# Rule-transformed token embeddings, attention and top-two gated expert layers

A Trainium2 kernel in raw Bass, and a series of changes to it. Each change is traced through the code, then its result is given.

The kernel gathers table rows per token into `etok`, sorts the tokens by rule into tiles of 64 rows with a scatter to `emb_sorted`, multiplies each tile by its rule's matrix on the tensor engine, and stores the results to `y_sorted`, from which `bring` gathers them back into `hbuf` by the same `pos`. A software pipeline over batches `b` and sixteen steps `k` then runs layer norm, attention and a top-two gated expert layer, with auxiliary steps listed by `aux_at` in one order that the tensor, scalar, vector and Pool engines follow. For these steps the tensor engine writes PSUM banks chosen by `place_of`, and before such a bank is used again `drained` waits for the semaphore that its last reader raises. The scalar and vector engines empty the banks, Pool issues the indirect transfers and folds partial sums into `hbuf`, and the sync queue moves stacked operands and outputs. Ordering between engines is by explicit semaphores, with one `y_loaded` count per batch and one `e_got` count per eight chunks.

## The inputs

The reference program's inputs, by name, type and shape:

~~~text
x: int32 [8, 512]
L0_tok_base_embeddings: float32 [8000, 64]
L0_tok_rule_transform: float32 [100, 64, 64]
L0_tok_token_rules: int32 [8000]
L0_attn_Q: float32 [8, 32, 64]
L0_attn_K: float32 [8, 32, 64]
L0_attn_VO: float32 [8, 64, 64]
L0_ffn_Wg: float32 [64, 8]
L0_ffn_bg: float32 [8]
L0_ffn_bias: float32 [8]
L0_ffn_W1: float32 [8, 64, 128]
L0_ffn_b1: float32 [8, 128]
L0_ffn_W2: float32 [8, 128, 64]
L0_ffn_b2: float32 [8, 64]
~~~

## The kernel

This version passes the check below. Parts that the changes do not touch are left out, as marked.

~~~python
from contextlib import ExitStack
from itertools import chain
import numpy as np
import concourse.bass as bass
from concourse import mybir
COPIES = 8
def shape_constants():
    p = np.arange(128)
    eye = np.eye(128)
    before = (p[:, None] < p[None, :]).astype(np.float64)
    ramp = np.broadcast_to(p[None, :], (128, 128))
    cols = np.stack([p, p + 128], axis=1)
    c = np.arange(8)
    earlier = np.broadcast_to((c[None, :] < c[:, None]).reshape(1, 64), (128, 64))
    copy = (p % COPIES)[:, None]
    return np.concatenate([eye, before, ramp, cols, earlier, copy], axis=1).astype(np.float32)
def packed_weights(Q, K, VO, Wg, bg, gbias, W1, b1, W2, b2):
    H, R, D = Q.shape
    NE, _, HID = W1.shape
    half = [m.reshape(2, H // 2 * R, D) for m in (Q, K)]
    wqk = np.concatenate([h.transpose(2, 0, 1).reshape(D, -1) for h in half], axis=1)
    w1 = W1.transpose(1, 0, 2).reshape(D, -1)
# ... lines 23 to 33 left out
def lm_tower_kernel(nc, ids_in, table, rules, weights, consts, out, dims):
    F32, F32R, BF16, I32 = mybir.dt.float32, mybir.dt.float32r, mybir.dt.bfloat16, mybir.dt.int32
    ALU, ACT, AX = mybir.AluOpType, mybir.ActivationFunctionType, mybir.AxisListType
    B, T, VOCAB, D, NR, H, R, NE, HID = dims
    ROW = table.shape[1]
    J = T // 128
    NC = B * J
    QC = 8
    NQ = NC // QC
    TS = 64
    SHIFT = 6
    GT = 512 // TS
    FIRST = 2 * J
    SPAN = ((0, FIRST), (FIRST, NC))
    NG = [-(-(NR + ((hi - lo) * 128 - 1) // TS) // GT) for lo, hi in SPAN]
    BASE = (0, NG[0])
    TOTAL = NG[0] + NG[1]
    PAIRS = [[g] if g + 1 == end else [g, g + 1] for base, n in zip(BASE, NG) for end in (base + n,)
             for g in range(base, base + n, 2)]
    NP0 = -(-NG[0] // 2)
    XNR, XAR = 2, 3
    NE_IN = 8
    AHEAD = 3
    WARM = 10
    NPAIR = H // 2
    EPS = 1e-5
    SC = 1.0 / float(D) ** 0.5
    NSTAY = 2 * NPAIR * D + NPAIR * D + NE * D + NE + NE // 2 + 3 * NE
    NLOAD = 4 * 128 + NE * HID
    LEAD = 12
    ctx = ExitStack()
    with ctx:
        def sb(name, shape, dt=F32):
            return ctx.enter_context(nc.sbuf_tensor(name, shape, dt))
        def sem(name):
            return ctx.enter_context(nc.semaphore(name))
        bank = [ctx.enter_context(nc.psum_tensor(f"bank{i}", [128, 512], F32)) for i in range(8)]
        emb_sorted = [nc.dram_tensor(f"emb_sorted{i}", (NG[i] * 512, D), F32, kind="Internal").ap() for i in range(2)]
        y_sorted = [nc.dram_tensor(f"y_sorted{i}", (NG[i] * 512, D), F32, kind="Internal").ap() for i in range(2)]
        NPROB = 4
# ... lines 74 to 121 left out
        vtmp = r_sb[:, NE * 512:NE * 512 + 16 * D].rearrange("p (i n) -> p i n", i=2)
        acc = r_sb[:, NE * 512 + 16 * D:NE * 512 + 32 * D].rearrange("p (i n) -> p i n", i=2)
        etok = ctxT[:].rearrange("p a q t -> p (a q t)")[:, 0:NC * ROW].rearrange("p (c e) -> p c e", e=ROW)
        ids = sb("ids", [128, 2, NC], I32)
        trow = sb("trow", [1, 2, 128], I32)
        e_in = sb("e_in", [128, NE_IN, 4 * D])
        y_out = sb("y_out", [TS, 4, GT * D])
        eT = sb("eT", [128, 2, 512])
        with ExitStack() as part:
            front = part.enter_context(nc.sbuf_tensor("front", [128, 4 * H * 512], F32))
            load = front[:, 0:NLOAD]
            wqk_f, w1_f = load[:, 0:512], load[:, 512:512 + NE * HID]
            zrow = front[:, NLOAD:NLOAD + 1280]
            def tb(name, shape, dt=F32):
                return part.enter_context(nc.sbuf_tensor(name, shape, dt))
# ... lines 137 to 149 left out
        with ExitStack() as part:
            qs = part.enter_context(nc.sbuf_tensor("qs", [97, 2, H, 512], F32R))
            ks = part.enter_context(nc.sbuf_tensor("ks", [97, 2, H, 512], F32R))
            prob = part.enter_context(nc.sbuf_tensor("prob", [128, NPROB, 2, 512], F32))
# ... lines 154 to 160 left out
        S = {n: sem(n) for n in names}
# ... lines 162 to 165 left out
        XT, PROJ, MT, RT, VO_STEPS = 4, (5, 6, 7, 8), (13, 5), 6, (9, 11, 13, 14)
        XT2, GATE, UP, DOWN, BACK = 7, 8, (9, 10, 11, 12, 13, 14, 15, 15), (12, 15, 15), (1, 2, 3, 4)
        LAST = B - 1
        HALF = J // 2
        HW = HALF * 128
        def tiles_of(f):
            return (0, J) if f < LAST else ((f - LAST) * HALF, (f - LAST + 1) * HALF)
        def pass_of(b, i):
            return b if b < LAST else LAST + i // HALF
        def last_stage(k):
            def up(f, experts):
                return [("up", f, e) for e in experts]
            def down(f, pairs=range(NE // 2)):
                return [("down", f, p) for p in pairs]
            def back(b, tiles):
                return [("back", b, j) for j in tiles]
            return {0: down(LAST - 3, (3,)),
# ... lines 183 to 187 left out
                    6: up(LAST - 2, (2, 3, 4)) + [("weigh", LAST - 2, 0), ("norm", LAST - 1, 0)],
                    7: up(LAST - 2, (5, 6, 7)) + [("pick", LAST - 2, 1)],
                    8: down(LAST - 2, (0, 1, 2)),
                    9: down(LAST - 2, (3,)) + [("xT2", LAST - 1, 0)] + back(LAST - 2, (0,)),
                    10: back(LAST - 2, (1, 2, 3)) + [("gate", LAST - 1, 0)],
                    11: up(LAST - 1, (0, 1, 2)) + [("pick", LAST - 1, 0)],
                    12: up(LAST - 1, (3, 4, 5)) + [("weigh", LAST - 1, 0)],
                    13: up(LAST - 1, (6, 7)) + [("rt", LAST, 0), ("vo", LAST, 0), ("vo", LAST, 1), ("pick", LAST - 1, 1)],
                    14: down(LAST - 1),
                    15: back(LAST - 1, (0, 1)) + [("norm", LAST, 0)]}[k]
        def ending():
            f = LAST
            return ([("back", f - 1, 2), ("xT2", f, 0), ("back", f - 1, 3), ("vo", f, 2), ("vo", f, 3), ("gate", f, 0), ("rt", f + 1, 0),
                     ("fold", f, 2), ("fold", f, 3)]
                    + [("up", f, e) for e in range(NE)] + [("norm", f + 1, 0)] + [("down", f, p) for p in range(NE // 2)]
                    + [("xT2", f + 1, 0), ("pick", f, 0), ("weigh", f, 0), ("pick", f, 1), ("back", f, 0), ("back", f, 1), ("gate", f + 1, 0)]
                    + [("up", f + 1, e) for e in range(NE)] + [("pick", f + 1, 0), ("weigh", f + 1, 0), ("pick", f + 1, 1)]
                    + [("down", f + 1, p) for p in range(NE // 2)]
                    + [("back", f, 2), ("fold", f, 2 + J), ("back", f, 3), ("fold", f, 3 + J)])
        R_AT = [(-1, 14), (-1, 15)] + [(0, g // 3) for g in range(18)]
        def x_at(nb):
            return {1: (0, 2), 2: (0, 13)}.get(nb, (nb - 2, XT))
        def proj_at(nb):
            return {1: ((0, 2), (0, 2), (0, 3), (0, 3)), 2: ((0, 14), (0, 14), (0, 15), (0, 15))}.get(
                nb, [(nb - 2, k) for k in PROJ])
        def aux_at(b, k):
            todo = []
            if b == LAST:
                return last_stage(k)
            if b == B:
                return [] if k else ending()
            if k == 0 and 0 <= b - 3 < B:
                todo.append(("down", b - 3, 3))
            if k == MT[1] and 0 <= b < B:
                todo.append(("mt", b, 1))
            if k in BACK and 0 <= b - 3 < B:
                todo.append(("back", b - 3, BACK.index(k)))
            todo += [("xT", nb, 0) for nb in range(B) if x_at(nb) == (b, k)]
            todo += [("proj", nb, i) for nb in range(B) for i in range(4) if proj_at(nb)[i] == (b, k)]
            if k == XT2 and 0 <= b - 2 < B:
                todo.append(("xT2", b - 2, 0))
            if k == RT and 0 <= b - 1 < B:
                todo.append(("rt", b - 1, 0))
            if k == GATE and 0 <= b - 2 < B:
                todo.append(("gate", b - 2, 0))
            if k == MT[0] and 0 <= b + 1 < B:
                todo.append(("mt", b + 1, 0))
            if k in VO_STEPS and 0 <= b - 1 < B:
                todo.append(("vo", b - 1, VO_STEPS.index(k)))
            if 0 <= b - 2 < B:
                todo += [("up", b - 2, e) for e in range(NE) if UP[e] == k]
                todo += [("down", b - 2, p) for p in range(3) if DOWN[p] == k]
            for g in range(TOTAL - BASE[1] + 1):
                if R_AT[g] == (b, k):
                    todo += [("rT", BASE[1] + g, 0)] if g < NG[1] else []
                    todo += [("rule", BASE[1] + g - 1, 0)] if g else []
            return todo
        order = [a for b in range(-2, B + 1) for k in range(16) for a in aux_at(b, k)
                 if a[0] not in ("norm", "pick", "weigh", "fold")]
        slot = {a: n for n, a in enumerate(order)}
        three, six = slot["up", LAST - 2, 2], slot["back", LAST - 1, 2]
        place_of = [6 + n % 2 if n < three else (6, 7, 4)[n % 3] if n < six else (6, 7, 4, 0, 1, 2)[n % 6]
                    for n in range(len(order))]
        def ring(a):
            return bank[place_of[slot[a]]]
        def drained(eng, a):
            here = place_of[slot[a]]
            users = [n for n in range(slot[a]) if place_of[n] == here]
            if not users:
                if here == 4:
                    eng.wait_ge(S["mx_done"], 32 * B)
                if here < 3:
                    eng.wait_ge(S["exp_done"], 32 * B)
                return
            n = users[-1]
            kind, b, i = order[n]
            if kind == "rT":
                eng.wait_ge(S["eT_ok"], b + 1)
            if kind == "rule":
                eng.wait_ge(S["y_ok"], b + 1)
            if kind == "mt":
                eng.wait_ge(S["negm_ready"], 2 * b + i + 1)
            if kind == "rt":
                eng.wait_ge(S["rsum_ready"], b + 1)
            if kind == "vo":
                eng.wait_ge(S["vo_used"], J * b + i + 1)
            if kind == "xT":
                eng.wait_ge(S["xs_ready"], b + 1)
            if kind == "proj":
                eng.wait_ge(S["qk_lo"], 4 * b + i + 1)
            if kind == "xT2":
                eng.wait_ge(S["xs2_ready"], b + 1)
            if kind == "gate":
                eng.wait_ge(S["gate_used"], b + 1)
            if kind == "up":
                eng.wait_ge(S["relu_done"], NE * b + i + 1)
            if kind == "down":
                eng.wait_ge(S["dn_ok"], NE // 2 * b + i + 1)
            if kind == "back":
                eng.wait_ge(S["bk_used"], J * b + i + 1)
        def at_once(a):
            return a[1] == LAST and a[2] >= HALF
        sums = [a for a in order if a[0] in ("vo", "back") and not at_once(a)]
        term = {a: n for n, a in enumerate(sums)}
        def folded(eng, a):
            if term[a] >= 2:
                kind, b, i = sums[term[a] - 2]
                eng.wait_ge(S["h1_ready" if kind == "vo" else "h2_ready"], J * b + i + 1)
        def s_units(b, k):
            nb, kk = divmod(16 * b + k + LEAD, 16)
            return [(nb, 2 * kk), (nb, 2 * kk + 1)] if 0 <= nb < B else []
        gate_exps = [(b + 2, 15) for b in range(B - 3)]
        def scored(u):
            ub, r = divmod(u, 32)
            k = r // 2
            if ub < LAST:
                return ub, r // 8, r // 2 % 4, None
            return ub, k // 8 * 2 + k // 2 % 2, k % 2 * 2 + r % 2, k // 4 % 2
        def summed(n):
            return bank[5 if n < 2 else (3, 5)[n % 2]]
        def x2_of(f):
            return xs[:, 1, :] if f < LAST else xs[:, 0, (f - LAST) * HW:(f - LAST + 1) * HW]
        def hid_of(f):
            if f < LAST:
                return hid
            if f == LAST:
                return e_in[:].rearrange("p g n -> p (g n)").rearrange("p (e n) -> p e n", n=HW)
            return ctxT[:, (LAST - 1) % 2].rearrange("p q t -> p (q t)").rearrange("p (e n) -> p e n", n=HW)
        NST = 3
        es = [t.rearrange("(g p s) d -> p g (s d)", p=128, s=4) for t in emb_sorted]
        ys = [t.rearrange("(g h m s) d -> g m h (s d)", h=2, m=TS, s=4) for t in y_sorted]
        def load_pair(eng, n):
            i = n >= NP0
            g, at_ = PAIRS[n][0] - BASE[i], 2 * n % NE_IN
            w = len(PAIRS[n])
            eng.dma_start(e_in[:, at_:at_ + w, :], es[i][:, g:g + w, :]).then_inc(e_in_sem[i][n % (NE_IN // 2)], 16)
        def store_group(eng, g):
            i = g >= NG[0]
            eng.dma_start(ys[i][g - BASE[i]], y_out[:, g % 4, :].rearrange("m (h n) -> m h n", h=2)).then_inc(y_out_sem[i][g % 4], 16)
        def store_sent(eng, g):
            if g >= 0:
                i = g >= NG[0]
                eng.wait_ge(y_out_sem[i][g % 4], 16 * len(range(g, BASE[i] - 1, -4)))
        def loaded(g):
            n, r = next((n, p.index(g)) for n, p in enumerate(PAIRS) if g in p)
            return n, 2 * n % NE_IN + r
        block = ctx.enter_context(nc.Block())
        @block.sync
        def _(sp):
            sp.dma_start(ids[:, 0, :], ids_in).then_inc(S["ids_in"], 16)
            sp.dma_start(cst[:], consts).then_inc(S["cst_in"], 16)
            sp.dma_start(r_sb[0:D, :], rules).then_inc(S["rules_in"], 16)
            sp.wait_ge(e_got[0], 16 * QC)
            sp.dma_start(stay[:], weights[:, 0:NSTAY]).then_inc(S["w_in"], 16)
            sp.dma_start(load, weights[:, NSTAY:NSTAY + NLOAD]).then_inc(S["w_in"], 16)
            sp.wait_ge(S["scattered_0"], 16 * FIRST)
            for n in range(NP0 + AHEAD):
                if n < NP0:
# ... lines 346 to 348 left out
                for g in PAIRS[n - AHEAD] if n >= AHEAD else ():
                    sp.wait_ge(S["y_ok"], g + 1)
                    store_group(sp, g)
            sp.wait_ge(S["ones_ok"], 1)
# ... lines 353 to 356 left out
            def stack(b, g):
                if g == 0:
                    sp.wait_ge(S["qk_lo"], 4 * b + 4)
                if b >= 2:
                    sp.wait_ge(S["exp_done"], 32 * (b - 2) + 8 * (g + 1))
                for s, src in enumerate((qk_h, qk_l, qk_h)):
                    sp.dma_start(qs[32 * s:32 * s + 32, b % 2, 2 * g:2 * g + 2, :].bitcast(F32),
                                 src[32 * g:32 * g + 32, 0:2, :].bitcast(F32)).then_inc(S[f"stack_{g}"], 16)
                for s, src in enumerate((qk_h, qk_h, qk_l) if b else ()):
                    sp.dma_start(ks[32 * s:32 * s + 32, b % 2, 2 * g:2 * g + 2, :].bitcast(F32),
                                 src[32 * g:32 * g + 32, 2:4, :].bitcast(F32)).then_inc(S[f"stack_{g}"], 16)
            def max_row(b, half):
                sp.wait_ge(S["negm_ready"], 2 * b + half + 1)
                sp.dma_start(qs[96:97, b % 2, 4 * half:4 * half + 4, :].rearrange("o h (t n) -> o (h t) n", n=128).bitcast(F32),
                             negm[:, half, :].bitcast(F32)).then_inc(S["m_in"], 16)
                sp.wait_ge(S["m_in"], 32 * b + 16 * half + 16)
            def put(b, lo, hi):
                sp.dma_start(out[b].rearrange("(p j) d -> p j d", j=J)[:, lo:hi, :],
                             hbuf[:, b * J + lo:b * J + hi, :]).then_inc(S["out_done"], 16)
# ... lines 376 to 399 left out
            def half_row(th):
                sp.wait_ge(S["ctx_copied"], NPAIR * LAST + (6, 8)[th])
                sp.wait_ge(S["rt_ps"], LAST)
                for hh in range(2):
                    sp.dma_start(srow[4 * hh:4 * hh + 4, th * HW:(th + 1) * HW],
                                 ctxT[64 * hh:64 * hh + 1, LAST % 2, :, th * HW:(th + 1) * HW]).then_inc(S["srow_in"], 16)
# ... lines 406 to 410 left out
            put(LAST - 1, 0, J)
            sp.wait_ge(S["h2_ready"], J * LAST + HALF)
            put(LAST, 0, HALF)
            sp.wait_ge(S["h2_last"], HALF)
            put(LAST, HALF, J)
            sp.wait_ge(S["out_done"], 16 * (B + 1))
        @block.gpsimd
        def _(pool):
            pool.wait_ge(S["ids_ok"], 1)
            def fetch(chunks):
                for c in chunks:
                    nc.gpsimd.indirect_dma_start(etok[:, c, :], None, table,
                                                 bass.IndirectOffsetOnAxis(ap=ids[:, 1, c:c + 1], axis=0)).then_inc(e_got[c // QC], 16)
            def place(i, chunks):
                for c in chunks:
                    if c % QC == 0:
                        pool.wait_ge(S["pos_ok"], c // QC + 1)
                    nc.gpsimd.indirect_dma_start(emb_sorted[i], bass.IndirectOffsetOnAxis(ap=pos[:, c:c + 1], axis=0),
                                                 etok[:, c, 0:D], None).then_inc(S[f"scattered_{i}"], 16)
                    if c == 2:
                        nc.gpsimd.memset(mark[:], 0.0).then_inc(S["scatters_issued"], 1)
            def bring(i, b):
                for c in range(b * J, (b + 1) * J):
                    nc.gpsimd.indirect_dma_start(hbuf[:, c, :], None, y_sorted[i],
                                                 bass.IndirectOffsetOnAxis(ap=pos[:, c:c + 1], axis=0)).then_inc(y_loaded[b], 16)
            def values(b):
                pool.wait_ge(S["xn_ready"], b + 1)
                if b >= XAR:
                    pool.wait_ge(S["pv_done"], 16 * (b + 1 - XAR))
                nc.gpsimd.tensor_copy(xa[:, b % XAR, :, 1:D], xn[:, b % XNR, :, 0, 1:D]).then_inc(S["xa_ready"], 1)
            fetch(range(FIRST + 10))
            pool.wait_ge(S["zeroed_0"], 16 * 3)
            place(0, range(FIRST))
            fetch(range(FIRST + 10, NC))
            nc.gpsimd.memset(xa[:], 1.0).then_inc(S["xa_set"], 1)
            pool.wait_ge(S["xa_set"], 1)
            for g in range(NG[0] - 4, NG[0]):
                store_sent(pool, g)
            bring(0, 0)
            pool.wait_ge(S["zeroed_1"], 16 * 4)
            place(1, range(FIRST, FIRST + 2 * QC))
            values(0)
            place(1, range(FIRST + 2 * QC, NC))
            pool.wait_ge(S["scattered_1"], 16 * (NC - FIRST))
            for n in range(NP0, len(PAIRS) + AHEAD):
                if n < len(PAIRS):
                    if n >= NE_IN // 2:
                        pool.wait_ge(S["eT_ps"], PAIRS[n - NE_IN // 2][-1] + 1)
                    load_pair(pool, n)
                if n == NP0 + 2:
                    bring(0, 1)
                for g in PAIRS[n - AHEAD] if n >= NP0 + AHEAD else ():
                    pool.wait_ge(S["y_ok"], g + 1)
                    store_group(pool, g)
                if n == NP0 + 6:
                    values(1)
            for g in range(TOTAL - 4, TOTAL):
                store_sent(pool, g)
            for b in range(2, B):
                bring(1, b)
            n = 0
            def fold(a_, done, ready):
                nonlocal n
                _, b, i = a_
                c = J * b + i
                pool.wait_ge(S[done], c + 1)
                v, a = vtmp[:, term[a_] % 2, :], acc[:, term[a_] % 2, :]
                src = v
                width = 4 * D
                at = 0
                while width >= D:
                    nc.gpsimd.tensor_tensor(a[:, at:at + width], src[:, 0:width], src[:, width:2 * width], ALU.add).then_inc(S["pool_chain"], 1)
                    n += 1
                    pool.wait_ge(S["pool_chain"], n)
                    src = a[:, at:at + width]
                    at += width
                    width //= 2
                nc.gpsimd.tensor_tensor(hbuf[:, c, :], hbuf[:, c, :], src, ALU.add).then_inc(S[ready], 1)
            for b in range(-2, B + 1):
                if 2 <= b + 2 < B:
                    values(b + 2)
                for k in range(16):
                    for a in aux_at(b, k):
                        if a[0] == "vo" and not at_once(a):
                            fold(a, "vo_used", "h1_ready")
                        if a[0] == "back" and not at_once(a):
                            fold(a, "bk_used", "h2_ready")
        @block.scalar
        def _(act):
            act.wait_ge(S["zero_set"], 1)
            for i, parts in enumerate((3, 4)):
                if i:
                    act.wait_ge(e_got[0], 16 * QC)
                flat = emb_sorted[i].rearrange("(z p s) d -> z p (s d)", z=parts, p=128)
                for z in range(parts):
                    act.dma_start(flat[z], zrow[:, 0:NG[i] * 4 * D // parts]).then_inc(S[f"zeroed_{i}"], 16)
            act.wait_ge(S["w_in"], 16 * 2)
            nc.scalar.copy(wqk_h[:].rearrange("p o n -> p (o n)"), wqk_f).then_inc(S["w_h"], 1)
            nc.scalar.copy(w1_h[:], w1_f).then_inc(S["w_h"], 1)
            nc.scalar.copy(wg_h[:], wg_f).then_inc(S["w_h"], 1)
            act.wait_ge(S["cons_ok"], 3)
            nc.scalar.copy(ones_r[:], ones_f[0:32, :]).then_inc(S["ones_ok"], 1)
            for g in range(NG[0]):
                act.wait_ge(S["eT_ps"], g + 1)
# ... lines 515 to 519 left out
            for b in range(-2, B + 1):
                for k in range(16):
# ... lines 522 to 535 left out
                    if b == LAST and k % 2:
# ... lines 537 to 539 left out
                        act.wait_ge(S["srow_in"], 32 * (b - 1))
                        nc.scalar.copy(ctxT[:, b % 2, pair, th * HW:(th + 1) * HW], summed(n)[:, 0:HW]).then_inc(S["ctx_copied"], 1)
                    if k % 4 == 3 and 0 <= b < LAST:
                        pair = k // 4
                        act.wait_ge(S["pv_done"], 16 * b + k + 1)
                        if b >= 2:
                            act.wait_ge(S["vo_ps"], J * (b - 1))
                            act.wait_ge(S["srow_in"], 32 * (b - 1))
                        nc.scalar.copy(ctxT[:, b % 2, pair, :], bank[5][:]).then_inc(S["ctx_copied"], 1)
                    for a in aux_at(b, k):
                        kind, ab, i = a
# ... lines 551 to 553 left out
                            for r in range(2):
                                ins = nc.scalar.copy(eT[0:D, ab % 2, r * 256:(r + 1) * 256], ring(a)[64 * r:64 * r + 64, 0:256])
                            ins.then_inc(S["eT_ok"], 1)
                        if kind == "rule":
                            act.wait_ge(S["y_ps"], ab + 1)
                            store_sent(act, ab - 4)
                            nc.scalar.copy(y_out[:, ab % 4, :], ring(a)[0:TS, :]).then_inc(S["y_ok"], 1)
                        if kind == "xT":
                            act.wait_ge(S["xT_ps"], ab + 1)
                            if ab >= 1:
                                act.wait_ge(S["proj_ps"], 4 * ab)
                            nc.scalar.copy(xs[:, 0, :], ring(a)[:]).then_inc(S["x_hi"], 1)
                        if kind == "xT2":
                            act.wait_ge(S["xT2_ps"], ab + 1)
# ... lines 568 to 571 left out
                            x2 = x2_of(ab)
                            nc.scalar.copy(x2, ring(a)[:, 0:x2.shape[1]]).then_inc(S["x2_hi"], 1)
                        if kind == "weigh":
                            lo, hi = tiles_of(ab)
                            act.wait_ge(S["gd_ready"], ab + 1)
                            nc.scalar.activation(gs[:, 5, lo:hi], gs[:, 4, lo:hi], ACT.Exp).then_inc(S["ge_ready"], 1)
                        if kind == "down":
                            act.wait_ge(S["dn_ps"], NE // 2 * ab + i + 1)
                            nc.scalar.activation(hid_of(ab)[:, 2 * i, :], ring(a)[:, 0:x2_of(ab).shape[1]], ACT.Identity, bias=b2_f[:, i:i + 1]).then_inc(S["dn_ok"], 1)
                        if kind == "up":
                            u = NE * ab + i
# ... lines 583 to 587 left out
                            if ab > LAST:
                                act.wait_ge(S["vo_ps"], J * LAST)
                                act.wait_ge(S["srow_in"], 32 * LAST)
                            nc.scalar.activation(hid_of(ab)[:, i, :], ring(a)[:, 0:x2_of(ab).shape[1]], ACT.Relu, bias=b1_f[:, i:i + 1]).then_inc(S["relu_done"], 1)
                        if kind == "proj":
                            act.wait_ge(S["proj_ps"], 4 * ab + i + 1)
                            if ab >= 1:
                                for g in range(4):
                                    act.wait_ge(S[f"stack_{g}"], 96 * ab)
                            nc.scalar.copy(qk_h[:, i, :], ring(a)[:]).then_inc(S["qk_hi"], 1)
                        if kind == "mt":
                            act.wait_ge(S["mt_ps"], 2 * ab + i + 1)
# ... lines 600 to 606 left out
        def _(dve):
            V = nc.vector
            linked = [0]
            def link(ins):
                linked[0] += 1
                ins.then_inc(S["dve_chain"], 1)
                dve.wait_ge(S["dve_chain"], linked[0])
            def wrap_clamp(f, tmp, size):
                link(V.tensor_scalar(tmp, f, 0.0, float(size), ALU.is_lt, ALU.mult))
                link(V.tensor_tensor(f, f, tmp, ALU.add))
                link(V.tensor_scalar(f, f, 0.0, float(size - 1), ALU.max, ALU.min))
# ... lines 618 to 631 left out
            def look(i, q):
# ... lines 633 to 639 left out
                V.tensor_tensor(oh[:, c0 - lo:c1 - lo, :], ramp_f[:, 0:NR].unsqueeze(1).to_broadcast([128, QC, NR]),
                                rf.unsqueeze(2).to_broadcast([128, QC, NR]), ALU.is_equal).then_inc(S["oh_ok"], 1)
                dve.wait_ge(S["oh_ok"], q + 1)
                yield
# ... lines 644 to 652 left out
            def starts(i):
                dve.wait_ge(S["ranked"], i + 1)
                link(V.tensor_scalar(cnt_i[:, 0, :], tot, 1.0, -1.0, ALU.max, ALU.add))
                link(V.tensor_scalar(cnt_i[:, 1, :], cnt_i[:, 0, :], SHIFT, None, ALU.logical_shift_right))
                link(V.tensor_copy(more, cnt_i[:, 1, :]))
                link(V.tensor_tensor_scan(ends, more, zero_nr[:], 0.0, ALU.add, ALU.add))
                link(V.tensor_tensor(first, ends, more, ALU.subtract))
                link(V.scalar_tensor_tensor(key, first, float(B * T), cum, ALU.mult, ALU.add))
            def slots(i, q):
# ... lines 662 to 668 left out
                link(V.tensor_scalar(ahead, both, (B * T).bit_length() - 1, None, ALU.logical_shift_right))
                link(V.tensor_scalar(at_in, both, TS - 1, 2, ALU.bitwise_and, ALU.logical_shift_left))
                link(V.tensor_tensor(past, nth, ahead, ALU.add))
                link(V.scalar_tensor_tensor(gap, past, float(NR - 1), rule_i[:, c0:c1], ALU.add, ALU.subtract))
                link(V.scalar_tensor_tensor(past, nth, 1.0, gap, ALU.min, ALU.mult))
                link(V.tensor_tensor(tile_, past, rule_i[:, c0:c1], ALU.add))
                link(V.tensor_scalar(hi, tile_, 2, 8, ALU.logical_shift_right, ALU.logical_shift_left))
                link(V.tensor_scalar(low, tile_, 3, None, ALU.bitwise_and))
                link(V.tensor_tensor(two, hi, at_in, ALU.bitwise_or))
                V.tensor_tensor(pos[:, c0:c1], two, low, ALU.bitwise_or).then_inc(S["pos_ok"], 1)
                dve.wait_ge(S["pos_ok"], q + 1)
            def tile_rules(i):
                link(V.tensor_scalar(cnt[:, 4, :], ends, part_f[:, 0:1], None, ALU.is_le))
                link(V.tensor_reduce(trule[:], cnt[:, 4, :], AX.X, ALU.add))
                V.tensor_scalar(trule[:], trule[:], float(NR - 1), float(D), ALU.min, ALU.mult).then_inc(S["trule_ok"], 1)
                dve.wait_ge(S["trowed"], i + 1)
                V.tensor_copy(trow[:, i, :], bank[5][0:1, 0:128]).then_inc(S["trow_ok"], 1)
            def run(steps):
                for _ in steps:
                    pass
# ... lines 689 to 698 left out
            for hh in range(2):
                r = slice(64 * hh, 64 * hh + 64)
                V.tensor_tensor(vo_blk[r, :, hh, :], vo_blk[r, :, hh, :], vo_row0[r, :, :], ALU.subtract).then_inc(S["w_ok"], 1)
            V.tensor_scalar(gi[:], ramp_f[:, 0:NE], 1000.0, None, ALU.add).then_inc(S["w_ok"], 1)
            later = chain(look(1, 2), look(1, 3))
            for g in range(NG[0]):
                dve.wait_ge(S["y_ps"], g + 1)
                store_sent(dve, g - 4)
                V.tensor_copy(y_out[:, g % 4, :], bank[2 + g % 2][0:TS, :]).then_inc(S["y_ok"], 1)
                if 5 <= g < 9 or g >= 11:
                    next(later, None)
            run(later)
            starts(1)
            slots(1, 1)
            slots(1, 2)
# ... lines 714 to 751 left out
            def gate(b, logits):
                dve.wait_ge(S["gate_ps"], b + 1)
                lo, hi = tiles_of(b)
                n = hi - lo
                l, eq, cand, oh1, l2, oh2, t1, t2 = (gt[:, i, lo:hi, :] for i in range(8))
                m1, i1, m2, i2, dd, ee, w1_, w2_ = (gs[:, i, lo:hi] for i in range(8))
                w3 = [128, n, NE]
                ramp3 = ramp_f[:, 0:NE].unsqueeze(1).to_broadcast(w3)
                gi3 = gi[:].unsqueeze(1).to_broadcast(w3)
                def over_e(v):
                    return v.unsqueeze(2).to_broadcast(w3)
                V.tensor_tensor(l, logits[:, 0:n * NE].rearrange("p (j e) -> p j e", e=NE),
                                bg_f[:, 0, :].unsqueeze(1).to_broadcast(w3), ALU.add).then_inc(S["gate_used"], 1)
                dve.wait_ge(S["gate_used"], b + 1)
                yield
                link(V.tensor_tensor(l, l, bg_f[:, 1, :].unsqueeze(1).to_broadcast(w3), ALU.add))
                def pick(l_, m_, i_, oh_):
                    link(V.tensor_reduce(m_, l_, AX.X, ALU.max))
                    link(V.tensor_tensor(eq, l_, over_e(m_), ALU.is_equal))
                    yield
                    link(V.scalar_tensor_tensor(cand, eq, -1000.0, gi3, ALU.mult, ALU.add))
                    link(V.tensor_reduce(i_, cand, AX.X, ALU.min))
                    link(V.tensor_tensor(oh_, ramp3, over_e(i_), ALU.is_equal))
                yield from pick(l, m1, i1, oh1)
                yield
                link(V.scalar_tensor_tensor(l2, oh1, -3.0e38, l, ALU.mult, ALU.add))
                yield from pick(l2, m2, i2, oh2)
                V.tensor_tensor(dd, m2, m1, ALU.subtract).then_inc(S["gd_ready"], 1)
                yield
                dve.wait_ge(S["ge_ready"], b + 1)
                link(V.tensor_scalar(w2_, ee, 1.0, None, ALU.add))
                link(V.reciprocal(w1_, w2_))
                link(V.tensor_tensor(w2_, ee, w1_, ALU.mult))
                link(V.tensor_tensor(t1, oh1, over_e(w1_), ALU.mult))
                link(V.tensor_tensor(t2, oh2, over_e(w2_), ALU.mult))
                link(V.tensor_tensor(comb[:, lo:hi, :], t1, t2, ALU.add))
            gating = iter(())
            norms = []
            N_AT = {1: (0, 0), 2: (0, 10), 3: (0, 14)}
            for b in range(-2, B + 1):
                if b == -2:
                    run(layernorm(0, "xn_ready"))
                for k in range(16):
# ... lines 795 to 811 left out
                    for a in aux_at(b, k):
                        kind, ab, i = a
                        if kind == "xT":
                            dve.wait_ge(S["x_hi"], ab + 1)
                            lo_rows = xs[64:128, 0, :]
                            V.tensor_tensor(lo_rows, ring(a)[64:128, :], lo_rows.bitcast(F32), ALU.subtract).then_inc(S["xs_ready"], 1)
                        if kind == "xT2":
                            dve.wait_ge(S["x2_hi"], ab + 1)
                            x2 = x2_of(ab)
                            lo_rows = x2[64:128, :]
                            V.tensor_tensor(lo_rows, ring(a)[64:128, 0:x2.shape[1]], lo_rows.bitcast(F32), ALU.subtract).then_inc(S["xs2_ready"], 1)
                        if kind == "norm":
                            run(layernorm(ab, "xn2_ready"))
# ... lines 825 to 828 left out
                        if kind == "fold":
                            c, j = J * ab + i % J, i % J
                            t = prob[:, 0, j % HALF, :]
                            if i < J:
# ... lines 833 to 836 left out
                                V.tensor_tensor(t.rearrange("p (q t e) -> p t q e", t=2, e=D),
                                                src[:].rearrange("p (q t e) -> p t q e", t=2, e=D),
                                                rsum[:, j, :, :].unsqueeze(3).to_broadcast([128, 2, NPAIR, D]),
                                                ALU.mult).then_inc(S["vo_used"], 1)
                                dve.wait_ge(S["vo_used"], c + 1)
                            else:
                                src = ring(("back", ab, j))
                                dve.wait_ge(S["bk_ps"], c + 1)
                                V.tensor_tensor(t.rearrange("p (e d) -> p e d", d=D), src[:].rearrange("p (e d) -> p e d", d=D),
                                                comb[:, j, :].unsqueeze(2).to_broadcast([128, NE, D]), ALU.mult).then_inc(S["bk_used"], 1)
                                dve.wait_ge(S["bk_used"], c + 1)
                            link(V.tensor_reduce(ln_q[:, j, :], t.rearrange("p (g d) -> p d g", d=D), AX.X, ALU.add))
                            V.tensor_tensor(hbuf[:, c, :], hbuf[:, c, :], ln_q[:, j, :], ALU.add).then_inc(
                                S["h2_last" if i >= J else "h1_last"], 1)
                        if kind == "gate":
                            gating = gate(ab, ring(a))
                            next(gating)
                        if kind == "back" and not at_once(a):
                            dve.wait_ge(S["bk_ps"], J * ab + i + 1)
                            folded(dve, a)
                            V.tensor_tensor(vtmp[:, term[a] % 2, :].rearrange("p (e d) -> p e d", d=D),
                                            ring(a)[:].rearrange("p (e d) -> p e d", d=D),
                                            comb[:, i, :].unsqueeze(2).to_broadcast([128, NE, D]), ALU.mult).then_inc(S["bk_used"], 1)
                        if kind == "proj":
                            dve.wait_ge(S["qk_hi"], 4 * ab + i + 1)
                            V.tensor_tensor(qk_l[:, i, :], ring(a)[:], qk_h[:, i, :].bitcast(F32), ALU.subtract).then_inc(S["qk_lo"], 1)
                        if kind == "rt":
                            dve.wait_ge(S["rt_ps"], ab + 1)
                            if ab >= 1:
                                dve.wait_ge(S["vo_used"], J * min(ab, LAST))
                            lo, hi = tiles_of(ab)
                            V.reciprocal(rsum[:, lo:hi].rearrange("p j t q -> p (j t q)"), ring(a)[:, lo * 8:hi * 8]).then_inc(S["rsum_ready"], 1)
                        if kind == "vo" and not at_once(a):
                            n = J * ab + i
# ... lines 871 to 873 left out
                            V.tensor_tensor(vtmp[:, term[a] % 2, :].rearrange("p (q t e) -> p t q e", t=2, e=D),
                                            ring(a)[:].rearrange("p (q t e) -> p t q e", t=2, e=D),
                                            rsum[:, i, :, :].unsqueeze(3).to_broadcast([128, 2, NPAIR, D]),
                                            ALU.mult).then_inc(S["vo_used"], 1)
        @block.tensor
        def _(pe):
            M = nc.tensor.matmul
            pe.wait_ge(S["cons_ok"], 2)
            def count(i, q):
                lo, hi = SPAN[i]
                pe.wait_ge(S["oh_ok"], q + 1)
                if i:
                    pe.wait_ge(S["trow_ok"], i)
                for c in range(q * QC, (q + 1) * QC):
                    M(bank[4][:, 0:NR], before[:], oh[:, c - lo, :], start=c == lo, stop=c == hi - 1)
                    last = M(bank[5][:, 0:NR], ones_bf[:], oh[:, c - lo, :], start=c == lo, stop=c == hi - 1)
                if c == hi - 1:
                    last.then_inc(S["ranked"], 1)
            def rule_row(i):
                pe.wait_ge(S["trule_ok"], i + 1)
                M(bank[5][0:1, 0:128], trule[:], ident, start=True, stop=True).then_inc(S["trowed"], 1)
            tile_at = {}
            def columns(g):
                i = g >= NG[0]
                t = (g - BASE[i]) * GT
                n = max(0, t + GT - max(t, NR))
                tile_at[g] = [s * D for s in range(t, t + GT - n)]
                if n:
                    pe.wait_ge(S["trow_ok"], i + 1)
                    first = t + GT - n - NR
                    tile_at[g] += nc.values_load_multi_w_load_instructions(
                        trow[0:1, i, first:first + n], engines=[mybir.EngineType.PE], min_val=0, max_val=(NR - 1) * D,
                        skip_runtime_bounds_check_because="clamped above")[1]
            def turn(g, out_):
                n, at_ = loaded(g)
                i = n >= NP0
                pe.wait_ge(e_in_sem[i][n % (NE_IN // 2)], 16 * len(range(n, (0, NP0)[i] - 1, -NE_IN // 2)))
                for i in range(2):
                    last = nc.tensor.transpose(out_[:, i * 128:(i + 1) * 128], e_in[:, at_, 2 * i * D:2 * (i + 1) * D], ident)
                last.then_inc(S["eT_ps"], 1)
            def apply(g, out_):
                pe.wait_ge(S["eT_ok"], g + 1)
                for s in range(GT):
                    col = s % 2 * 256 + s % 4 // 2 * 128 + s // 4 * TS
                    at_ = tile_at[g][s]
                    last = M(out_[0:TS, s * D:(s + 1) * D], eT[:, g % 2, col:col + TS],
                             r_sb[:, at_:at_ + D] if isinstance(at_, int) else r_sb[:, bass.ds(at_, D)],
                             start=True, stop=True)
                last.then_inc(S["y_ps"], 1)
            count(0, 0)
            rule_row(0)
            pe.wait_ge(S["rules_in"], 16)
# ... lines 926 to 929 left out
            for g in range(NG[0] + 1):
# ... lines 931 to 935 left out
                if g >= 1:
                    if g >= 3:
                        pe.wait_ge(S["y_ok"], g - 2)
                    apply(g - 1, bank[2 + (g - 1) % 2])
                if g in (8, 11, 13):
                    count(1, (8, 11, 13).index(g) + 1)
            pe.wait_ge(S["y_ok"], NG[0])
            pe.wait_ge(S["w_ok"], 6)
            def aux(a):
# ... lines 945 to 1027 left out
                    def score_tile():
                        if not todo:
                            return
                        nb, u = todo.pop(0)
                        n = 32 * nb + u
                        h, tt = u // J, u % J
                        pe.wait_ge(S[f"stack_{h // 2}"], 96 * (nb + 1))
                        if n >= 2:
                            pe.wait_ge(S["mx_done"], n - 1)
                        M(bank[3 + n % 2][:], qs[0:96, nb % 2, h, tt * 128:(tt + 1) * 128], ks[0:96, nb % 2, h, :],
                          start=True, stop=True).then_inc(S["s_ps"], 1)
# ... lines 1039 to 1068 left out
INPUTS = ['x', 'L0_tok_base_embeddings', 'L0_tok_rule_transform', 'L0_tok_token_rules', 'L0_attn_Q', 'L0_attn_K',
          'L0_attn_VO', 'L0_ffn_Wg', 'L0_ffn_bg', 'L0_ffn_bias', 'L0_ffn_W1', 'L0_ffn_b1', 'L0_ffn_W2', 'L0_ffn_b2']
def kernel(**inputs):
# ... lines 1072 to 1087 left out
    args = [nc.dram_tensor(name, a.shape, mybir.dt.from_np(a.dtype), kind="ExternalInput").ap() for name, a in arrays.items()]
    out = nc.dram_tensor("out", (batch, seq, width), mybir.dt.float32, kind="ExternalOutput").ap()
# ... lines 1090 to 1094 left out
~~~

## The check

Each version is built for the chip and then run in the instruction-level simulator with its race detector on. The run must end, and the outputs must be finite and agree with the reference within bounds. A version can fail by a data race (a PSUM bank conflict among them), a semaphore race, a deadlock, NaN or inf, wrong values, a read of memory that it has not written, or a refusal by the build. The simulator fills memory that was never written with NaN and refuses most reads of bytes that still belong to an earlier tile.

## Change 1, to the kernel above

This one passes the check and is taken as given; some later changes start from it.

~~~diff
--- before.py
+++ after.py
@@ -125,7 +125,7 @@
         ids = sb("ids", [128, 2, NC], I32)
         trow = sb("trow", [1, 2, 128], I32)
         e_in = sb("e_in", [128, NE_IN, 4 * D])
-        y_out = sb("y_out", [TS, 4, GT * D])
+        y_out = sb("y_out", [128, 4, 4 * D])
         eT = sb("eT", [128, 2, 512])
         with ExitStack() as part:
             front = part.enter_context(nc.sbuf_tensor("front", [128, 4 * H * 512], F32))
@@ -315,7 +315,7 @@
             return ctxT[:, (LAST - 1) % 2].rearrange("p q t -> p (q t)").rearrange("p (e n) -> p e n", n=HW)
         NST = 3
         es = [t.rearrange("(g p s) d -> p g (s d)", p=128, s=4) for t in emb_sorted]
-        ys = [t.rearrange("(g h m s) d -> g m h (s d)", h=2, m=TS, s=4) for t in y_sorted]
+        ys = [t.rearrange("(g p s) d -> g p (s d)", p=128, s=4) for t in y_sorted]
         def load_pair(eng, n):
             i = n >= NP0
             g, at_ = PAIRS[n][0] - BASE[i], 2 * n % NE_IN
@@ -441,7 +441,10 @@
             fetch(range(FIRST + 10))
             pool.wait_ge(S["zeroed_0"], 16 * 3)
             place(0, range(FIRST))
-            fetch(range(FIRST + 10, NC))
+            for c in range(FIRST + 10, NC):
+                fetch((c,))
+                if c % 4 == 3:
+                    pool.wait_ge(e_got[c // QC], 16 * (c % QC + 1))
             nc.gpsimd.memset(xa[:], 1.0).then_inc(S["xa_set"], 1)
             pool.wait_ge(S["xa_set"], 1)
             for g in range(NG[0] - 4, NG[0]):
@@ -466,8 +469,8 @@
                     values(1)
             for g in range(TOTAL - 4, TOTAL):
                 store_sent(pool, g)
-            for b in range(2, B):
-                bring(1, b)
+            bring(1, 2)
+            bring(1, 3)
             n = 0
             def fold(a_, done, ready):
                 nonlocal n
@@ -487,6 +490,8 @@
                     width //= 2
                 nc.gpsimd.tensor_tensor(hbuf[:, c, :], hbuf[:, c, :], src, ALU.add).then_inc(S[ready], 1)
             for b in range(-2, B + 1):
+                if 1 <= b and b + 3 < B:
+                    bring(1, b + 3)
                 if 2 <= b + 2 < B:
                     values(b + 2)
                 for k in range(16):
@@ -557,7 +562,7 @@
                         if kind == "rule":
                             act.wait_ge(S["y_ps"], ab + 1)
                             store_sent(act, ab - 4)
-                            nc.scalar.copy(y_out[:, ab % 4, :], ring(a)[0:TS, :]).then_inc(S["y_ok"], 1)
+                            nc.scalar.copy(y_out[:, ab % 4, :], ring(a)[:, 0:4 * D]).then_inc(S["y_ok"], 1)
                         if kind == "xT":
                             act.wait_ge(S["xT_ps"], ab + 1)
                             if ab >= 1:
@@ -672,10 +677,12 @@
                 link(V.scalar_tensor_tensor(gap, past, float(NR - 1), rule_i[:, c0:c1], ALU.add, ALU.subtract))
                 link(V.scalar_tensor_tensor(past, nth, 1.0, gap, ALU.min, ALU.mult))
                 link(V.tensor_tensor(tile_, past, rule_i[:, c0:c1], ALU.add))
-                link(V.tensor_scalar(hi, tile_, 2, 8, ALU.logical_shift_right, ALU.logical_shift_left))
+                link(V.tensor_scalar(hi, tile_, 2, None, ALU.logical_shift_right))
                 link(V.tensor_scalar(low, tile_, 3, None, ALU.bitwise_and))
-                link(V.tensor_tensor(two, hi, at_in, ALU.bitwise_or))
-                V.tensor_tensor(pos[:, c0:c1], two, low, ALU.bitwise_or).then_inc(S["pos_ok"], 1)
+                link(V.tensor_scalar(mid, hi, float(NG[i]), float(NG[i] * 512 + 256), ALU.is_lt, ALU.mult))
+                link(V.scalar_tensor_tensor(two, hi, 512.0, mid, ALU.mult, ALU.add))
+                link(V.scalar_tensor_tensor(two, two, float(-NG[i] * 512), at_in, ALU.add, ALU.add))
+                V.tensor_tensor(pos[:, c0:c1], two, low, ALU.add).then_inc(S["pos_ok"], 1)
                 dve.wait_ge(S["pos_ok"], q + 1)
             def tile_rules(i):
                 link(V.tensor_scalar(cnt[:, 4, :], ends, part_f[:, 0:1], None, ALU.is_le))
@@ -704,7 +711,7 @@
             for g in range(NG[0]):
                 dve.wait_ge(S["y_ps"], g + 1)
                 store_sent(dve, g - 4)
-                V.tensor_copy(y_out[:, g % 4, :], bank[2 + g % 2][0:TS, :]).then_inc(S["y_ok"], 1)
+                V.tensor_copy(y_out[:, g % 4, :], bank[2 + g % 2][:, 0:4 * D]).then_inc(S["y_ok"], 1)
                 if 5 <= g < 9 or g >= 11:
                     next(later, None)
             run(later)
@@ -895,13 +902,14 @@
             tile_at = {}
             def columns(g):
                 i = g >= NG[0]
-                t = (g - BASE[i]) * GT
-                n = max(0, t + GT - max(t, NR))
-                tile_at[g] = [s * D for s in range(t, t + GT - n)]
+                at_ = (g - BASE[i]) * 4
+                t = NG[i] * 4 + at_
+                n = max(0, t + 4 - max(t, NR))
+                tile_at[g] = [[s * D for s in range(t, t + 4 - n)], [s * D for s in range(at_, at_ + 4)]]
                 if n:
                     pe.wait_ge(S["trow_ok"], i + 1)
-                    first = t + GT - n - NR
-                    tile_at[g] += nc.values_load_multi_w_load_instructions(
+                    first = t + 4 - n - NR
+                    tile_at[g][0] += nc.values_load_multi_w_load_instructions(
                         trow[0:1, i, first:first + n], engines=[mybir.EngineType.PE], min_val=0, max_val=(NR - 1) * D,
                         skip_runtime_bounds_check_because="clamped above")[1]
             def turn(g, out_):
@@ -913,10 +921,10 @@
                 last.then_inc(S["eT_ps"], 1)
             def apply(g, out_):
                 pe.wait_ge(S["eT_ok"], g + 1)
-                for s in range(GT):
-                    col = s % 2 * 256 + s % 4 // 2 * 128 + s // 4 * TS
-                    at_ = tile_at[g][s]
-                    last = M(out_[0:TS, s * D:(s + 1) * D], eT[:, g % 2, col:col + TS],
+                for c, half in ((c, half) for c in range(GT // 2) for half in range(2)):
+                    col = c % 2 * 256 + c // 2 * 128 + half * TS
+                    at_ = tile_at[g][half][c]
+                    last = M(out_[half * TS:(half + 1) * TS, c * D:(c + 1) * D], eT[:, g % 2, col:col + TS],
                              r_sb[:, at_:at_ + D] if isinstance(at_, int) else r_sb[:, bass.ds(at_, D)],
                              start=True, stop=True)
                 last.then_inc(S["y_ps"], 1)
~~~

## Change 2, on top of change 1

~~~diff
--- before.py
+++ after.py
@@ -323,7 +323,7 @@
             eng.dma_start(e_in[:, at_:at_ + w, :], es[i][:, g:g + w, :]).then_inc(e_in_sem[i][n % (NE_IN // 2)], 16)
         def store_group(eng, g):
             i = g >= NG[0]
-            eng.dma_start(ys[i][g - BASE[i]], y_out[:, g % 4, :].rearrange("m (h n) -> m h n", h=2)).then_inc(y_out_sem[i][g % 4], 16)
+            eng.dma_start(ys[i][g - BASE[i]], y_out[:, g % 4, :]).then_inc(y_out_sem[i][g % 4], 16)
         def store_sent(eng, g):
             if g >= 0:
                 i = g >= NG[0]
@@ -423,6 +423,8 @@
                                                  bass.IndirectOffsetOnAxis(ap=ids[:, 1, c:c + 1], axis=0)).then_inc(e_got[c // QC], 16)
             def place(i, chunks):
                 for c in chunks:
+                    if i and c % 4 == 0:
+                        pool.wait_ge(S["scattered_1"], 16 * (c - FIRST))
                     if c % QC == 0:
                         pool.wait_ge(S["pos_ok"], c // QC + 1)
                     nc.gpsimd.indirect_dma_start(emb_sorted[i], bass.IndirectOffsetOnAxis(ap=pos[:, c:c + 1], axis=0),
@@ -441,10 +443,7 @@
             fetch(range(FIRST + 10))
             pool.wait_ge(S["zeroed_0"], 16 * 3)
             place(0, range(FIRST))
-            for c in range(FIRST + 10, NC):
-                fetch((c,))
-                if c % 4 == 3:
-                    pool.wait_ge(e_got[c // QC], 16 * (c % QC + 1))
+            fetch(range(FIRST + 10, NC))
             nc.gpsimd.memset(xa[:], 1.0).then_inc(S["xa_set"], 1)
             pool.wait_ge(S["xa_set"], 1)
             for g in range(NG[0] - 4, NG[0]):
~~~

The change stores `y_out` without splitting its free dimension, makes `place` wait on `scattered_1` every four chunks, and issues the later fetches without waits between them. Two things are to be checked: whether each `scattered_1` threshold is reachable from scatters already issued, and whether every read of `etok` is ordered behind its `e_got` count without the pool's own waits.

`place(1, ...)` covers chunks 8 to 23 and later 24 to 31, since `FIRST` is 8 and `NC` is 32. Its new wait asks for `16 * (c - FIRST)`. Chunk 8 asks for 0, chunk 12 for 64 with four scatters issued, and chunk 28 for 320 with twenty issued. Each increment comes from a scatter ahead of the wait in Pool's own program, and a transfer in flight waits on no semaphore, so every threshold is met.

Each scatter reads `etok[:, c, 0:D]` behind `pool.wait_ge(S["pos_ok"], c // QC + 1)`. `slots` raises `pos_ok` after computing `pos` from `rule_i[:, c0:c1]` for the same eight chunks. The kernel at the top holds this very line `fetch(range(FIRST + 10, NC))`, with that gate and no Pool wait on `e_got`, and is race-free, so the vector side already orders `etok`. Nothing there is touched, and `place` only gains waits.

The store now names 128 partitions of 256 floats on both sides, `y_out[:, g % 4, :]` and `ys[i][g - BASE[i]]`, so p meets rows `4p` to `4p+3`.

Verdict: it passes the check.

Result: the version passed the check.

## Change 3, to the kernel above

~~~diff
--- before.py
+++ after.py
@@ -191,17 +191,17 @@
                     9: down(LAST - 2, (3,)) + [("xT2", LAST - 1, 0)] + back(LAST - 2, (0,)),
                     10: back(LAST - 2, (1, 2, 3)) + [("gate", LAST - 1, 0)],
                     11: up(LAST - 1, (0, 1, 2)) + [("pick", LAST - 1, 0)],
-                    12: up(LAST - 1, (3, 4, 5)) + [("weigh", LAST - 1, 0)],
-                    13: up(LAST - 1, (6, 7)) + [("rt", LAST, 0), ("vo", LAST, 0), ("vo", LAST, 1), ("pick", LAST - 1, 1)],
-                    14: down(LAST - 1),
-                    15: back(LAST - 1, (0, 1)) + [("norm", LAST, 0)]}[k]
+                    12: up(LAST - 1, (3, 4)) + [("rt", LAST, 0), ("vo", LAST, 0), ("weigh", LAST - 1, 0)],
+                    13: [("vo", LAST, 1)] + up(LAST - 1, (5, 6)) + [("pick", LAST - 1, 1)],
+                    14: up(LAST - 1, (7,)) + [("norm", LAST, 0)],
+                    15: [("xT2", LAST, 0)] + down(LAST - 1, (0, 1)) + [("gate", LAST, 0), ("pick", LAST, 0), ("weigh", LAST, 0)]}[k]
         def ending():
             f = LAST
-            return ([("back", f - 1, 2), ("xT2", f, 0), ("back", f - 1, 3), ("vo", f, 2), ("vo", f, 3), ("gate", f, 0), ("rt", f + 1, 0),
-                     ("fold", f, 2), ("fold", f, 3)]
-                    + [("up", f, e) for e in range(NE)] + [("norm", f + 1, 0)] + [("down", f, p) for p in range(NE // 2)]
-                    + [("xT2", f + 1, 0), ("pick", f, 0), ("weigh", f, 0), ("pick", f, 1), ("back", f, 0), ("back", f, 1), ("gate", f + 1, 0)]
-                    + [("up", f + 1, e) for e in range(NE)] + [("pick", f + 1, 0), ("weigh", f + 1, 0), ("pick", f + 1, 1)]
+            return ([("vo", f, 2), ("vo", f, 3), ("down", f - 1, 2), ("rt", f + 1, 0), ("fold", f, 2), ("fold", f, 3), ("down", f - 1, 3)]
+                    + [("up", f, e) for e in range(NE)] + [("norm", f + 1, 0), ("down", f, 0), ("down", f, 1), ("xT2", f + 1, 0)]
+                    + [("back", f - 1, j) for j in range(J)] + [("gate", f + 1, 0), ("down", f, 2), ("down", f, 3)]
+                    + [("up", f + 1, e) for e in range(NE)] + [("pick", f, 1), ("back", f, 0), ("back", f, 1)]
+                    + [("gates", f + 1, 0), ("pick", f + 1, 0), ("weigh", f + 1, 0), ("pick", f + 1, 1)]
                     + [("down", f + 1, p) for p in range(NE // 2)]
                     + [("back", f, 2), ("fold", f, 2 + J), ("back", f, 3), ("fold", f, 3 + J)])
         R_AT = [(-1, 14), (-1, 15)] + [(0, g // 3) for g in range(18)]
@@ -243,9 +243,9 @@
                     todo += [("rule", BASE[1] + g - 1, 0)] if g else []
             return todo
         order = [a for b in range(-2, B + 1) for k in range(16) for a in aux_at(b, k)
-                 if a[0] not in ("norm", "pick", "weigh", "fold")]
+                 if a[0] not in ("norm", "pick", "weigh", "fold", "gates")]
         slot = {a: n for n, a in enumerate(order)}
-        three, six = slot["up", LAST - 2, 2], slot["back", LAST - 1, 2]
+        three, six = slot["up", LAST - 2, 2], slot["vo", LAST, HALF]
         place_of = [6 + n % 2 if n < three else (6, 7, 4)[n % 3] if n < six else (6, 7, 4, 0, 1, 2)[n % 6]
                     for n in range(len(order))]
         def ring(a):
@@ -848,8 +848,8 @@
                             link(V.tensor_reduce(ln_q[:, j, :], t.rearrange("p (g d) -> p d g", d=D), AX.X, ALU.add))
                             V.tensor_tensor(hbuf[:, c, :], hbuf[:, c, :], ln_q[:, j, :], ALU.add).then_inc(
                                 S["h2_last" if i >= J else "h1_last"], 1)
-                        if kind == "gate":
-                            gating = gate(ab, ring(a))
+                        if kind == "gate" and ab <= LAST or kind == "gates":
+                            gating = gate(ab, ring(("gate", ab, 0)))
                             next(gating)
                         if kind == "back" and not at_once(a):
                             dve.wait_ge(S["bk_ps"], J * ab + i + 1)
~~~

The change reorders the auxiliary steps of the last stages and of `ending`, and starts the vector work of the final gate at a separate `gates` step. Two things are to be checked: whether `comb` keeps the weights of batch `LAST - 1` until its `back` steps have read them, and whether `gate_used` can advance before the tensor engine needs the bank of `("gate", LAST + 1, 0)` again.

`gate` writes `comb[:, lo:hi, :]` after its last `yield`, behind the `ge_ready` wait that a `weigh` step supplies. For `f = LAST` that is tiles 0 and 1, which the `back` steps of `LAST - 1` also read. `ending` lists those four steps before `("pick", f, 1)`, the step that closes this gate, so on the vector queue the reads come first.

From `("vo", f, 2)` on, each PSUM step takes the next of six banks; `pick` and `gates` take none. After `("gate", f + 1, 0)` come two `down` steps and `up` 0, 1 and 2, so `("up", f + 1, 3)` is the sixth and returns to the gate's bank. `drained` asks there for `gate_used` at `LAST + 2` = 9.

That increment now starts at `("gates", f + 1, 0)`, behind `("back", f, 0)` on the vector queue, which waits for `bk_ps` at `J * LAST + 1` = 29. The tensor engine issues that `back` after all eight `up` steps, and its matmuls go in program order (the Trainium skill, "TensorE: Matmul & The Clock Gate"). `up` 3 waits for `gates`, `gates` for `back`, `back` for `up` 3.

Verdict: it deadlocks.

Result: the version deadlocked.

~~~text
DeadlockException: Deadlock detected!
simulate(): machine quiescent with 33 timeline(s) still parked — deadlock:
  core 0 I-1279: parked on SemWait { wait: SyncWait { sync_type: semaphore, id: 168, ant_name: Some("bk_used"), wait_mode: sem_ge_imm, wait_value: Some(29), wait_reg: None }, receive_overhead_ns: 35 }
  core 0 I-1281: parked on DeviceAcquire { device: Engine { engine: Pool, component: WAIT_STAGE }, role: OTHER, parts: DeviceParts { mask: 65535, mode: 0 } }
  core 0 I-1283: parked on DeviceAcquire { device: Engine { engine: Pool, component: WAIT_STAGE }, role: OTHER, parts: DeviceParts { mask: 65535, mode: 0 } }
  core 0 I-1285: parked on DeviceAcquire { device: Engine { engine: Pool, component: WAIT_STAGE }, role: OTHER, parts: DeviceParts { mask: 65535, mode: 0 } }
[cut]
~~~

## Change 4, on top of change 1

~~~diff
--- before.py
+++ after.py
@@ -323,7 +323,7 @@
             eng.dma_start(e_in[:, at_:at_ + w, :], es[i][:, g:g + w, :]).then_inc(e_in_sem[i][n % (NE_IN // 2)], 16)
         def store_group(eng, g):
             i = g >= NG[0]
-            eng.dma_start(ys[i][g - BASE[i]], y_out[:, g % 4, :].rearrange("m (h n) -> m h n", h=2)).then_inc(y_out_sem[i][g % 4], 16)
+            eng.dma_start(ys[i][g - BASE[i]], y_out[:, g % 4, :]).then_inc(y_out_sem[i][g % 4], 16)
         def store_sent(eng, g):
             if g >= 0:
                 i = g >= NG[0]
@@ -423,6 +423,8 @@
                                                  bass.IndirectOffsetOnAxis(ap=ids[:, 1, c:c + 1], axis=0)).then_inc(e_got[c // QC], 16)
             def place(i, chunks):
                 for c in chunks:
+                    if i and c % 4 == 0:
+                        pool.wait_ge(S["scattered_1"], 16 * (c - FIRST))
                     if c % QC == 0:
                         pool.wait_ge(S["pos_ok"], c // QC + 1)
                     nc.gpsimd.indirect_dma_start(emb_sorted[i], bass.IndirectOffsetOnAxis(ap=pos[:, c:c + 1], axis=0),
@@ -469,8 +471,8 @@
                     values(1)
             for g in range(TOTAL - 4, TOTAL):
                 store_sent(pool, g)
-            bring(1, 2)
-            bring(1, 3)
+            for b in range(2, B):
+                bring(1, b)
             n = 0
             def fold(a_, done, ready):
                 nonlocal n
~~~

The change stores `y_out` without splitting its free dimension, makes `place` wait on `scattered_1` every four chunks, and restores the loop of `bring` calls ahead of the folds, keeping the `bring` inside the batch loop. Two things are to be checked: whether no gather into `hbuf` can land after the `y_loaded` wait that guards its readers, and whether each `scattered_1` threshold is reachable when waited on.

`for b in range(2, B): bring(1, b)` issues gathers for batches 2 to 7 before the folds. The batch loop still holds `if 1 <= b and b + 3 < B: bring(1, b + 3)`, which at b = 1 to 4 issues batches 4 to 7 again. At b = 1 the second `bring(1, 4)` writes `hbuf[:, 16:20, :]`, the rows that the first one writes.

Between the two, Pool waits in the batch loop only in `values(2)`, for `xn_ready` at 3, which covers batches 0 to 2. No Pool line waits on `y_loaded[4]`. The Trainium skill's page "DMA: Bandwidth & Descriptors" says that transfers on one queue and engine are not ordered in their writes; only a completion count orders them. So two writes of the same bytes can be open together. Readers need 64 from `y_loaded[4]`, which now receives 128, so the second gather can land after their wait and even after a `fold` addition, erasing it.

In `place`, chunk 12 asks `scattered_1` for 64 after four scatters and chunk 28 for 320 after twenty, so those waits end. The unordered rewrite of `hbuf` is the race.

Verdict: it fails with a data race.

Result: the version failed with a data race.

~~~text
RaceCondition: Single-core race (core 0)
WRITE(hbuf) without proper synchronization with prior op WRITE(hbuf) that updates y_loaded4 to 16, but this WRITE only waited on y_loaded4 >= 0. Both are SDMA packets (numbered per (queue, engine) ring, over the whole run, in the order their producers registered them): prior is packets on SWDGE queue 0 (qPoolDynamic) engines 0,1,2,3,4,5,6,7,8,9,10,11,12,13,14,15 (#109 on engine 0); current is packets on SWDGE queue 0 (qPoolDynamic) engines 0,1,2,3,4,5,6,7,8,9,10,11,12,13,14,15 (#125 on engine 0): same ring (engine 0), but no packet from #109 up to (not including) #125 carries DMB or WB, and a  [cut]
[cut]
~~~
